# PSUM placement and ordering of the key-value sums per head pair in the linear-attention part

A Trainium2 kernel in raw Bass, reviewed for correctness before it was run.

## The reference

~~~python
import numpy as np
import jax
import jax.numpy as jnp
def _softmax(x, axis=-1):
    return jax.nn.softmax(x, axis=axis)
def _gelu(x):
    return jax.nn.gelu(x, approximate=True)
def _silu(x):
    return jax.nn.silu(x)
def _sigmoid(x):
    return jax.nn.sigmoid(x)
def _layernorm(x, axis=-1, eps=1e-05):
    m = jnp.mean(x, axis=axis, keepdims=True)
    v = jnp.var(x, axis=axis, keepdims=True)
    return (x - m) / jnp.sqrt(v + eps)
def _scatter_add(tgt, idx, src, axis=0):
    return tgt.at[idx].add(src)
def _segment_sum(src, seg, n):
    return jax.ops.segment_sum(src, seg, n)
kernel_name = 'mk_gps_d1_gnn_r8_9b73bc'
def setup_inputs(seed: int=0):
    np.random.seed(seed)
    _w = jnp.asarray
    def _rec_inputs():
        import jax
        import jax.numpy as jnp
        _gk = jax.random.key(seed)
        x = -0.0003929 + 0.9999 * jax.random.normal(jax.random.fold_in(_gk, 1), (1250, 512), jnp.float32)
        _s = jax.random.randint(jax.random.fold_in(_gk, 2), (10000,), 0, 1250, jnp.int32)
        _d = jax.random.randint(jax.random.fold_in(_gk, 3), (10000,), 0, 1250, jnp.int32)
        _loop = jnp.arange(1250, dtype=jnp.int32)
        src = jnp.concatenate([_s, _d, _loop])
        dst = jnp.concatenate([_d, _s, _loop])
        _o = jnp.argsort(dst, stable=True)
        src = src[_o]
        dst = dst[_o]
        return (x, src, dst)
    x, src, dst = _rec_inputs()
    def _L0_gnn_setup():
        import jax, jax.numpy as jnp
        import numpy as np
        N_NODES = 4096
        N_EDGES = 32768
        D = 512
        NUM_EXPERTS = 4
        TOP_K = 2
        LAYERS = 2
        key = jax.random.key(seed)
        ks = jax.random.split(key, 8)
        x = jax.random.normal(ks[0], (N_NODES, D), dtype=jnp.float32)
        edge_index = jax.random.randint(ks[1], (2, N_EDGES), 0, N_NODES, dtype=jnp.int64)
        s = 1.0 / np.sqrt(D)
        gate_W = jax.random.uniform(ks[2], (D, NUM_EXPERTS), jnp.float32, -s, s)
        gate_b = jax.random.uniform(ks[3], (NUM_EXPERTS,), jnp.float32, -s, s)
        Wl = jax.random.uniform(ks[4], (NUM_EXPERTS, LAYERS, D, D), jnp.float32, -s, s)
        bl = jax.random.uniform(ks[5], (NUM_EXPERTS, LAYERS, D), jnp.float32, -s, s)
        Wr = jax.random.uniform(ks[6], (NUM_EXPERTS, LAYERS, D, D), jnp.float32, -s, s)
        return {'x': x, 'gate_W': gate_W, 'gate_b': gate_b, 'Wl': Wl, 'bl': bl, 'Wr': Wr, 'edge_index': edge_index}
    _L0_gnn_all = _L0_gnn_setup()
    _L0_gnn_in = {k: v for k, v in _L0_gnn_all.items() if k in ('gate_W', 'gate_b', 'Wl', 'bl', 'Wr')}
    del _L0_gnn_all
    def _L0_mix_setup():
        import jax, jax.numpy as jnp
        import numpy as np
        DIM = 512
        HEADS = 8
        DIM_HEAD = 64
        INNER = HEADS * DIM_HEAD
        key = jax.random.key(seed)
        k1, k2, k3, k4 = jax.random.split(key, 4)
        x = jax.random.normal(k1, (4, 1024, DIM), dtype=jnp.float32)
        w_qkv = jax.random.normal(k2, (DIM, 3 * INNER), dtype=jnp.float32) / np.sqrt(DIM)
        w_out = jax.random.normal(k3, (INNER, DIM), dtype=jnp.float32) / np.sqrt(INNER)
        b_out = jax.random.normal(k4, (DIM,), dtype=jnp.float32) * 0.01
        return {'x': x, 'w_qkv': w_qkv, 'w_out': w_out, 'b_out': b_out}
    _L0_mix_all = _L0_mix_setup()
    _L0_mix_in = {k: v for k, v in _L0_mix_all.items() if k in ('w_qkv', 'w_out', 'b_out')}
    del _L0_mix_all
    def _L0_ffn_setup():
        import jax, jax.numpy as jnp
        import numpy as np
        D_MODEL = 512
        D_FF = 512
        N_EXPERTS = 16
        TOP_K = 3
        BATCH, SEQ = (1, 256)
        def _swiglu(combined):
            gate, up = jnp.split(combined, 2, axis=-1)
            return jax.nn.silu(gate) * up
        key = jax.random.key(seed)
        ks = jax.random.split(key, 6)
        x = jax.random.normal(ks[0], (BATCH, SEQ, D_MODEL), dtype=jnp.float32)
        gate_w = 0.01 * jax.random.normal(ks[1], (N_EXPERTS, D_MODEL), dtype=jnp.float32)
        expert_bias = jnp.zeros((N_EXPERTS,), dtype=jnp.float32)
        shared_gate_up = 0.02 * jax.random.normal(ks[2], (2 * D_FF, D_MODEL), dtype=jnp.float32)
        shared_down = 0.02 * jax.random.normal(ks[3], (D_MODEL, D_FF), dtype=jnp.float32)
        expert_gate_up = 0.02 * jax.random.normal(ks[4], (N_EXPERTS, 2 * D_FF, D_MODEL), dtype=jnp.float32)
        expert_down = 0.02 * jax.random.normal(ks[5], (N_EXPERTS, D_MODEL, D_FF), dtype=jnp.float32)
        return {'x': x, 'gate_w': gate_w, 'expert_bias': expert_bias, 'shared_gate_up': shared_gate_up, 'shared_down': shared_down, 'expert_gate_up': expert_gate_up, 'expert_down': expert_down}
    _L0_ffn_all = _L0_ffn_setup()
    _L0_ffn_in = {k: v for k, v in _L0_ffn_all.items() if k in ('gate_w', 'expert_bias', 'shared_gate_up', 'shared_down', 'expert_gate_up', 'expert_down')}
    del _L0_ffn_all
    return {'x': x, 'src': src, 'dst': dst, 'L0_gnn_gate_W': _L0_gnn_in['gate_W'], 'L0_gnn_gate_b': _L0_gnn_in['gate_b'], 'L0_gnn_Wl': _L0_gnn_in['Wl'], 'L0_gnn_bl': _L0_gnn_in['bl'], 'L0_gnn_Wr': _L0_gnn_in['Wr'], 'L0_mix_w_qkv': _L0_mix_in['w_qkv'], 'L0_mix_w_out': _L0_mix_in['w_out'], 'L0_mix_b_out': _L0_mix_in['b_out'], 'L0_ffn_gate_w': _L0_ffn_in['gate_w'], 'L0_ffn_expert_bias': _L0_ffn_in['expert_bias'], 'L0_ffn_shared_gate_up': _L0_ffn_in['shared_gate_up'], 'L0_ffn_shared_down': _L0_ffn_in['shared_down'], 'L0_ffn_expert_gate_up': _L0_ffn_in['expert_gate_up'], 'L0_ffn_expert_down': _L0_ffn_in['expert_down']}
def reference(x, src, dst, L0_gnn_gate_W, L0_gnn_gate_b, L0_gnn_Wl, L0_gnn_bl, L0_gnn_Wr, L0_mix_w_qkv, L0_mix_w_out, L0_mix_b_out, L0_ffn_gate_w, L0_ffn_expert_bias, L0_ffn_shared_gate_up, L0_ffn_shared_down, L0_ffn_expert_gate_up, L0_ffn_expert_down):
    import jax
    import jax.numpy as jnp
    def _L0_gnn_ref(x, gate_W, gate_b, Wl, bl, Wr, edge_index):
        import jax, jax.numpy as jnp
        import numpy as np
        N_NODES = 4096
        N_EDGES = 32768
        D = 512
        NUM_EXPERTS = 4
        TOP_K = 2
        LAYERS = 2
        n = x.shape[0]
        src, dst = (edge_index[0], edge_index[1])
        gates = jax.nn.softmax(x @ gate_W + gate_b, axis=-1)
        top_v, top_i = jax.lax.top_k(gates, TOP_K)
        deg = jax.ops.segment_sum(jnp.ones((src.shape[0],), x.dtype), dst, num_segments=n)
        inv_deg = jnp.where(deg > 0, 1.0 / jnp.maximum(deg, 1.0), 0.0)[:, None]
        def sage_conv(h, W_l, b_l, W_r):
            aggr = jax.ops.segment_sum(h[src], dst, num_segments=n) * inv_deg
            return aggr @ W_l + b_l + h @ W_r
        expert_outs = []
        for e in range(NUM_EXPERTS):
            h = x
            for l in range(LAYERS):
                h = sage_conv(h, Wl[e, l], bl[e, l], Wr[e, l])
                h = jax.nn.relu(h)
            expert_outs.append(h)
        expert_outputs = jnp.stack(expert_outs, axis=1)
        sel = jnp.take_along_axis(expert_outputs, top_i[:, :, None], axis=1)
        out = jnp.sum(sel * top_v[:, :, None], axis=1)
        return out
    def _L0_mix_ref(x, w_qkv, w_out, b_out):
        import jax, jax.numpy as jnp
        import numpy as np
        DIM = 512
        HEADS = 8
        DIM_HEAD = 64
        INNER = HEADS * DIM_HEAD
        b, n, d = x.shape
        qkv = x @ w_qkv
        q, k, v = jnp.split(qkv, 3, axis=-1)
        def to_heads(t):
            return t.reshape(b, n, HEADS, DIM_HEAD).transpose(0, 2, 1, 3)
        q, k, v = map(to_heads, (q, k, v))
        q = jax.nn.elu(q) + 1.0
        k = jax.nn.elu(k) + 1.0
        kv = jnp.einsum('bhnd,bhnm->bhdm', k, v)
        z = 1.0 / (jnp.einsum('bhnd,bhd->bhn', q, k.sum(axis=2)) + 1e-06)
        out = jnp.einsum('bhnd,bhdm->bhnm', q, kv) * z[..., None]
        out = out.transpose(0, 2, 1, 3).reshape(b, n, INNER)
        return out @ w_out + b_out
    def _L0_ffn_ref(x, gate_w, expert_bias, shared_gate_up, shared_down, expert_gate_up, expert_down):
        import jax, jax.numpy as jnp
        import numpy as np
        D_MODEL = 512
        D_FF = 512
        N_EXPERTS = 16
        TOP_K = 3
        BATCH, SEQ = (1, 256)
        def _swiglu(combined):
            gate, up = jnp.split(combined, 2, axis=-1)
            return jax.nn.silu(gate) * up
        B, S, D = x.shape
        xf = x.reshape(-1, D)
        shared_out = _swiglu(xf @ shared_gate_up.T) @ shared_down.T
        logits = xf @ gate_w.T
        affinity = jax.nn.sigmoid(logits)
        routing_scores = affinity + expert_bias
        _, sel = jax.lax.top_k(routing_scores, TOP_K)
        sel_aff = jnp.take_along_axis(affinity, sel, axis=1)
        gating = sel_aff / (sel_aff.sum(axis=-1, keepdims=True) + 1e-09)
        combined = jnp.einsum('td,efd->tef', xf, expert_gate_up)
        hidden = _swiglu(combined)
        expert_out = jnp.einsum('tef,edf->ted', hidden, expert_down)
        sel_out = jnp.take_along_axis(expert_out, sel[:, :, None], axis=1)
        routed_out = jnp.einsum('tk,tkd->td', gating, sel_out)
        out = shared_out + routed_out
        return out.reshape(B, S, D)
    edge_index = jnp.stack([src, dst])
    xn = _layernorm(x, axis=-1)
    x = x + _L0_gnn_ref(xn, L0_gnn_gate_W, L0_gnn_gate_b, L0_gnn_Wl, L0_gnn_bl, L0_gnn_Wr, edge_index) + _L0_mix_ref(xn[None], L0_mix_w_qkv, L0_mix_w_out, L0_mix_b_out)[0]
    x = x + _L0_ffn_ref(_layernorm(x, axis=-1)[None], L0_ffn_gate_w, L0_ffn_expert_bias, L0_ffn_shared_gate_up, L0_ffn_shared_down, L0_ffn_expert_gate_up, L0_ffn_expert_down)[0]
    return x
_drawn_inputs = setup_inputs
def setup_inputs(seed=0):
    import zlib
    import numpy as np
    out = dict(_drawn_inputs(seed))
    spreads = {'L0_ffn_expert_bias': (0.0, 0.742)}
    factors = {'L0_gnn_gate_b': 4.764, 'L0_gnn_bl': 5.527, 'L0_mix_b_out': 5.965, 'L0_ffn_gate_w': 8.992}
    for name, (base, spread) in spreads.items():
        noise = np.random.default_rng([zlib.crc32(name.encode()), seed]).standard_normal(out[name].shape)
        drawn = base * np.exp(spread * noise) if base else spread * noise
        out[name] = jnp.asarray(drawn.astype(out[name].dtype))
    for name, factor in factors.items():
        out[name] = (out[name] * factor).astype(out[name].dtype)
    return out
~~~

## The kernel before

This version passed the check below.

Parts that the change does not touch are left out, as marked.

~~~python
import math
from contextlib import ExitStack
import concourse.bass as bass
from concourse import mybir
from concourse.alu_op_type import AluOpType as ALU
F32, F32R, BF16 = mybir.dt.float32, mybir.dt.float32r, mybir.dt.bfloat16
I16, I32, U32 = mybir.dt.int16, mybir.dt.int32, mybir.dt.uint32
ACT = mybir.ActivationFunctionType
AX = mybir.AxisListType
P = 128
N, D, E = 1250, 512, 21250
NT = math.ceil(N / P)
NP = NT * P
LAST = N - (NT - 1) * P
KD = D // P
CHUNKS = [(0, 428), (428, 426), (854, 426)]
EPS = 1e-5
X_TILES = 3
ET = math.ceil(E / P)
EFULL = E // P
ETAIL = E - EFULL * P
WIN = 32
NW = NP // WIN
VISITS = 6
LONG = 3 * NW
ETP = ET + VISITS
KEY = NP + WIN
WC = NT * WIN
PAIR_AFTER_Q = {2: 0, 4: 1, 6: 2, 8: 3, 10: 4, 11: 5}
PAIR_AFTER_K = {2: 8, 5: 12, 8: 16}
PAIR_AFTER_V = {0: 6, 1: 7, 2: 9, 3: 10, 4: 11, 5: 13, 6: 14, 7: 15, 8: 17, 9: 18}
PAIR_AFTER_DEN = 19
O_AFTER = {5: 0, 6: 1, 7: 2, 9: 3, 10: 4, 11: 5}
DEN = 72
GE = 4
GSEL = 2
GTILES = (GSEL * N + GE * P) // P
AROW = NP + 16
INV, COEF = NP, NP + 1
ROWS = N + P
K2 = 2 * KD
W2_AFTER = {4: (0,), 5: (1,), 6: (2, 3), 7: (4, 5), 8: (6, 7)}
HP = 4
VW = 130
NE, TOPK, FF = 16, 3, 512
GU = 2 * FF
ROUTED = (TOPK * N + NE * P) // P
TILES = NT + ROUTED
ROW = 528
GCOL, SCOL, TCOL = D, D + 4, D + 8
WB = GU // P + D // P
RB = 4
PREP_BANKS = (3, 4, 6, 7)
PRING = len(PREP_BANKS)
SHARED_APART = 3
DUMP = N
LIVE_OF, LIVE_N = NE + 1, 2 * NE + 1
def program(nc, x, src, dst, gate_w, gate_b, wl, bl, wr, w_qkv, w_out, b_out, ffn_gate, ffn_bias,
# ... lines 59 to 61 left out
    def at(name, shape, dtype, offset):
        return nc.alloc_sbuf_tensor_at(name, shape, dtype, offset=base + offset)
    size = {F32: 4, F32R: 4, BF16: 2, I16: 2, I32: 4, U32: 4}
    place = [0]
    def here(name, shape, dtype):
# ... lines 67 to 71 left out
        assert base + place[0] <= nc.sbuf_usable_end, (name, place[0])
        return t
    ident = here("ident", [P, P], F32)
    valid = here("valid", [P, NT], F32)
# ... lines 76 to 88 left out
    X = here("X", [P, NT, D], F32)
    XN = here("XN", [P, NT, D], F32)
    XT = here("XT", [P, KD, NP], F32)
    AT = here("AT", [P, NT, NP], I16)
    R0 = place[0]
    XN_L = at("XN_L", [P, NT, D], F32R, X0 + NT * D * 4)
    K = here("K", [P, NT, D], F32)
    V0 = place[0]
    V = here("V", [P, NT, HP, VW], F32)
    QT = here("QT", [P, KD, NP], F32)
    W0 = place[0]
    WQKV = here("WQKV", [P, KD, 3 * D], F32)
    WO = [at(f"WO{s}", [P, KD, D], t, W0 + m * KD * D * 4)
          for s, t, m in (("", F32, 1), ("H", F32R, 0), ("L", F32R, 1))]
    QH = at("QH", [P, KD, NP], F32R, V0)
    QL = at("QL", [P, KD, NP], F32R, W0 - KD * NP * 4)
    expo = [here(f"expo{i}", [P, 512], F32) for i in range(3)]
    KVB = here("KVB", [P, HP, P], F32)
    KS = here("KS", [P, HP, 3 * DEN], F32)
# ... lines 108 to 149 left out
    GL = at("GL", [P, NT, D], F32R, X0 + NT * D * 4)
    XN_H = at("XN_H", [P, NT, D], F32R, R0)
    place[0] = R0
    GH = here("GH", [P, NT, D], F32R)
    AXT = here("AXT", [P, KD, NP], F32)
# ... lines 155 to 182 left out
    GUW = [here(f"GUW{s}", [P, 2, KD, GU], F32R) for s in "HL"]
    DNW = [here(f"DNW{s}", [P, 2, KD, D], F32R) for s in "HL"]
# ... lines 185 to 199 left out
    XR = here("XR", [P, NT, ROW], F32)
# ... lines 201 to 212 left out
    M = here("M", [P, NT + 1, NE], F32)
# ... lines 214 to 219 left out
    cnt = here("cnt", [P, 6, NE], F32)
    cnt_i = here("cnt_i", [P, NE], I32)
    live = here("live", [P, 4, NE], F32)
    io16p = here("io16p", [P, NE], F32)
    which = here("which", [P, 2, NE, NE], F32)
    upper = here("upper", [P, P], F32)
    ones2 = here("ones2", [P, P], F32)
    B = [ctx.enter_context(nc.psum_tensor(f"B{i}", [P, 512], F32)) for i in range(8)]
    counts = nc.dram_tensor("counts", [ROWS, AROW], F32, kind="Internal").ap()
    hidden = nc.dram_tensor("hidden", [ROWS, D], F32, kind="Internal").ap()
    chosen_ids = nc.dram_tensor("chosen_ids", [(GTILES + 2) * P, 16], U32, kind="Internal").ap()
    slots = nc.dram_tensor("slots", [(TILES + 1) * P, ROW], F32, kind="Internal").ap()
    def sem(name):
        return ctx.enter_context(nc.semaphore(name))
    ready = {n: sem(n) for n in (
        "x_zero", "edge_fill", "edge_in", "wqkv_in", "small_in", "consts", "chain", "pool_chain",
        "edge_keys", "edge_pe", "edge_bounds", "bounds_out", "xn_done", "var_done", "std_done",
        "xt_pe", "xt_done", "lg_pe", "ex_max", "ex_exp",
        "q_pe", "ft_relu", "q_exp", "q_done", "k_pe", "k_exp", "k_done", "v_pe", "v_done", "kv_pe", "kv_done",
        "at_pe", "den_pe", "den_done", "at_factor", "at_whole", "at_h", "at_done", "wo_h", "wo_l", "o_pe", "o_done", "mix_setup",
        "hot_ready", "lhot_ready", "long_pe", "long_done", "at_ready", "win_pe", "win_done",
        "bias_added", "xn_h", "xn_l", "conv_done", "conv_l", "ag_low_pe", "ag_pe", "ag_inv", "ag_scaled", "ag_tpe", "ag_done",
        "gm_made", "gm_sel", "gm_rank", "gm_slots", "gs_fill", "gs_put", "gs_in",
        "ar_pe", "ar_h", "ar_d", "ar_made", "x_out", "w1_in", "w2_in", "w1_h", "w1_l", "w2_h", "w2_l", "b1_in", "b2_in",
        "hs_h", "hs_l", "l1_pe", "t_done", "gh_done", "gl_done",
        "ar_in", "ow_in", "cv_pe", "cv_h", "cv_d", "cv_l", "ag2_pe", "ag2_s", "agt_pe", "agt_h", "agt_l",
        "owt_pe", "owt_h", "owt_l", "pr_pe", "ep_read", "ep_done", "meta_ok", "g_chain", "g_idx", "y2_added",
        "f_lg", "f_lgdone", "f_lgt", "f_aff", "f_sel", "f_rank", "f_slots", "f_ranked",
        "fill_made", "f_consts", "f_filled", "f_small", "f_placed", "fgt_pe", "fgt_done",
        "prep_pe", "prep_h", "prep_l", "xg_in", "xt_tpe", "xt_h", "xt_l", "gate_pe", "up_pe",
        "sig_done", "hid_done", "h_tpe", "ht_h", "ht_l", "dn_pe", "y_done", "y_added", "y_free", "meta_done",
        "t_chain", "xg_read", "waited",
    )}
    x_in = [sem(f"x_in{i}") for i in range(NT // X_TILES + 1)]
    t_out = [sem(f"t_out{i}") for i in range(2)]
    raw_in = [sem(f"raw_in{i}") for i in range(WB // RB)]
    S = ready
    block = ctx.enter_context(nc.Block())
    def cols(n):
        return slice(n * P, (n + 1) * P)
    def wait_first(eng, name, value):
        eng.wait_ge(S[name], value)
        eng.sem_inc(S["waited"], 1)
    def tiles_of(eng, e):
        s = eng.value_load(gn_i[0:1, e:e + 1], min_val=e, max_val=GTILES - GE + e)
        n = eng.value_load(gn_i[0:1, GE + e:GE + e + 1], min_val=1, max_val=NT)
        return s, n
    def tiles_made(eng):
        s, n = tiles_of(eng, GE - 1)
        return eng.snap(s + n, min_val=GE, max_val=GTILES)
    def tile_counter(eng, name):
        count = eng.alloc_register(name)
        eng.reg_mov(count, 0)
        return count
    def tiles_before(eng, count, e):
        return eng.snap(count, min_val=e, max_val=GTILES - GE + e)
    def chosen_tiles(eng, count, e, n, tile, between=lambda: None):
        tile(tiles_before(eng, count, e), True)
        eng.reg_add(count, count, 1)
        between()
        with eng.If(n > 1):
            with eng.Fori(1, n):
                tile(eng.snap(count, min_val=e + 1, max_val=GTILES - GE + e), False)
                eng.reg_add(count, count, 1)
    def counts_banks():
        return [(B[5][:, :], 0, 4), (B[6][:, :], 4, 4), (B[7][:, 0:2 * P], 8, 2)]
    def routed_tile(eng, count):
        eng.reg_add(count, count, 1)
        return eng.snap(count, min_val=1, max_val=ROUTED + 1)
    def bank4(b):
        return B[b][:, :].rearrange("p (k n) -> p k n", k=KD)
    def live_experts(eng):
        return eng.value_load(nt_i[0:1, LIVE_N:LIVE_N + 1], min_val=TOPK, max_val=NE)
    def experts(eng, tile, between=lambda i: None):
        for i in range(NT - 1):
            tile(0, False, i + 1)
            if i < SHARED_APART:
                between(i)
        eng.wait_ge(S["f_slots"], 1)
        tile(0, True)
        live_n = live_experts(eng)
        with eng.Fori(1, live_n) as e:
            n = eng.value_load(nt_i[0:1, bass.ds(e, 1)], min_val=1, max_val=NT)
            tile(e, True)
            with eng.If(n > 1):
                with eng.Fori(1, n):
                    tile(e, False)
        n = eng.value_load(nt_i[0:1, bass.ds(live_n, 1)], min_val=1, max_val=NT)
        with eng.Fori(0, n):
            tile(live_n, False)
    @block.sync
    def _(sp):
        for t0 in range(0, NT - 1, X_TILES):
            sp.dma_start(X[:, t0:t0 + X_TILES, :],
                         x[t0 * P:(t0 + X_TILES) * P, :].rearrange("(t p) d -> p t d", p=P)).then_inc(x_in[t0 // X_TILES], 16)
        sp.wait_ge(S["x_zero"], 1)
        sp.dma_start(X[0:LAST, NT - 1, :], x[(NT - 1) * P:N, :]).then_inc(x_in[-1], 16)
        sp.wait_ge(S["edge_fill"], 1)
        for k, t in enumerate((dst, src)):
            sp.dma_start(e_raw[:, 0, k, :], t[0:P * P].rearrange("(t p) -> t p", p=P)).then_inc(S["edge_in"], 16)
            sp.dma_start(e_raw[0:EFULL - P, 1, k, :],
                         t[P * P:EFULL * P].rearrange("(t p) -> t p", p=P)).then_inc(S["edge_in"], 16)
            sp.dma_start(e_raw[EFULL - P:EFULL - P + 1, 1, k, 0:ETAIL],
                         t[EFULL * P:E].rearrange("(t p) -> t p", t=1)).then_inc(S["edge_in"], 16)
        sp.dma_start(WQKV[:, :, :], w_qkv.rearrange("(k p) n -> p k n", p=P)).then_inc(S["wqkv_in"], 16)
        sp.wait_ge(S["fill_made"], 1)
        sp.dma_start(out[DUMP:DUMP + P, :], fill[:, 0:D]).then_inc(S["f_filled"], 16)
        for r0, c0, c1, t in [(NP, 0, D, counts), (NP, D, 2 * D, counts), (NP, 2 * D, AROW, counts), (NP, 0, D, hidden)]:
            sp.dma_start(t[r0:ROWS, c0:c1], fill[0:ROWS - NP, 0:c1 - c0]).then_inc(S["gs_fill"], 16)
        per = 8
        for t in range(NT, TILES + 1, per):
            n = min(per, TILES + 1 - t)
            sp.dma_start(slots[t * P:(t + n) * P, :].rearrange("(t p) c -> p t c", p=P),
                         fill[:, :].unsqueeze(1).to_broadcast([P, n, ROW])).then_inc(S["f_filled"], 16)
        sp.wait_ge(S["k_pe"], NT)
        sp.wait_ge(S["v_pe"], NT)
        sp.dma_start(WO[0][:, :, :], w_out.rearrange("(k p) n -> p k n", p=P)).then_inc(S["wqkv_in"], 16)
        def first_weights(e):
            for k, t in ((0, wr), (KD, wl)):
                sp.dma_start(W1R[:, k:k + KD, :], t[e, 0].rearrange("(k p) n -> p k n", p=P)).then_inc(S["w1_in"], 16)
        def second_weights(e):
            for k, t in ((0, wr), (KD, wl)):
                sp.dma_start(W2R[:, k:k + KD, :], t[e, 1].rearrange("(k p) n -> p k n", p=P)).then_inc(S["w2_in"], 16)
        def row_bias(dest, e, m, name):
            sp.dma_start(dest[:, :], bl[e, m, :].partition_broadcast(P)).then_inc(S[name], 16)
        sp.wait_ge(S["o_pe"], NT)
        first_weights(0)
        sp.wait_ge(S["o_done"], NT)
        sp.dma_start(out[0:(NT - 1) * P, :].rearrange("(t p) d -> p t d", p=P), X[:, 0:NT - 1, :]).then_inc(S["x_out"], 16)
# ... lines 349 to 401 left out
        def expert_at(j):
            return sp.value_load(nt_i[0:1, bass.ds(LIVE_OF + j, 1)], min_val=0, max_val=NE - 1)
        def raw_blocks(e, r):
            w = ex_gu[bass.ds(e, 1), r * RB * P:(r + 1) * RB * P, :] if r < 2 else ex_dn[bass.ds(e, 1)]
# ... lines 406 to 639 left out
    def _(act):
# ... lines 641 to 647 left out
        def window_pair(p):
            for w in (2 * p, 2 * p + 1):
                act.wait_ge(S["win_pe"], w + 1)
                act.activation(AT[:, :, w * WIN:(w + 1) * WIN],
                               B[6 + w % 2][:, 0:WC].rearrange("p (a w) -> p a w", a=NT), ACT.Copy).then_inc(S["win_done"], 1)
        def below(dest, bank, n, done_sem):
            act.activation(dest, bank, ACT.Relu, scale=-1.0).then_inc(S["ft_relu"], 1)
            act.wait_ge(S["ft_relu"], n + 1)
            act.activation(dest, dest, ACT.Exp, scale=-1.0).then_inc(S[done_sem], 1)
        for n in range(12):
            c, w = CHUNKS[n // KD]
            act.wait_ge(S["q_pe"], n + 1)
            if n >= 2:
                act.wait_ge(S["q_done"], n - 1)
            below(expo[n % 2][:, 0:w], B[n % 2][:, 0:w], n, "q_exp")
            if n in PAIR_AFTER_Q:
# ... lines 664 to 666 left out
        for i in range(NT):
            act.wait_ge(S["k_pe"], i + 1)
            if i < 2:
                act.wait_ge(S["q_done"], 11 + i)
            else:
                act.wait_ge(S["k_done"], i - 1)
# ... lines 673 to 684 left out
        act.activation(WO[1][:, :, :], WO[0][:, :, :], ACT.Copy).then_inc(S["wo_h"], 1)
        window_pair(PAIR_AFTER_DEN)
        act.wait_ge(S["kv_pe"], HP)
        for n in range(NT):
# ... lines 689 to 841 left out
    def _(dve):
# ... lines 843 to 912 left out
        T = B[2][:, :].rearrange("p (g k t) -> p g k t", g=2, k=2)
# ... lines 914 to 932 left out
        link(dve.tensor_reduce(bounds_i[:, LONG:LONG + 1], row_d[:, :], AX.X, ALU.max))
        dve.sem_inc(S["bounds_out"], 1)
        def feature(n, dest, e_tile, bank, exp_sem, done_sem):
            dve.wait_ge(S[exp_sem], n + 1)
            dve.scalar_tensor_tensor(dest, bank, 0.0, e_tile, op0=ALU.max, op1=ALU.add).then_inc(S[done_sem], 1)
        def one_hots(slot, v, tile_col, window):
            dve.tensor_scalar(low1[:, slot, v, :], iota_low[:, :], lowT[:, tile_col], None, ALU.is_equal)
            return dve.tensor_scalar(key1[:, slot, v, :], iota_key[:, :], keyT[:, tile_col],
                                     neg_win[:, window], ALU.subtract, ALU.is_equal)
        def hot_pair(p):
            for w in (2 * p, 2 * p + 1):
                lo = dve.value_load(bounds_i[0:1, w:w + 1], min_val=0, max_val=ET - 1)
                if w >= 2:
                    dve.wait_ge(S["win_pe"], w - 1)
                for v in range(VISITS):
                    one_hots(w % 2, v, bass.ds(lo + v, 1), slice(w, w + 1)).then_inc(S["hot_ready"], 1)
        def gate_maximum():
            dve.wait_ge(S["lg_pe"], NT)
            dve.wait_ge(S["mix_setup"], 1)
            link(dve.tensor_tensor(lg[:, :, 0:GE], B[5][:, 0:NT * GE].rearrange("p (t e) -> p t e", e=GE),
                                   gb[:, :].unsqueeze(1).to_broadcast([P, NT, GE]), ALU.add))
            link(dve.tensor_reduce(lt[:, 0, :], lg[:, :, 0:GE], AX.X, ALU.max))
            link(dve.tensor_tensor(lg[:, :, 0:GE], lg[:, :, 0:GE], lt[:, 0, :].unsqueeze(2).to_broadcast([P, NT, GE]),
                                   ALU.subtract))
            dve.sem_inc(S["ex_max"], 1)
        def gate_softmax():
            dve.wait_ge(S["ex_exp"], 1)
            link(dve.tensor_reduce(lt[:, 1, :], lg[:, :, 0:GE], AX.X, ALU.add))
            link(dve.reciprocal(lt[:, 2, :], lt[:, 1, :]))
            link(dve.tensor_tensor(lg[:, :, 0:GE], lg[:, :, 0:GE], lt[:, 2, :].unsqueeze(2).to_broadcast([P, NT, GE]),
                                   ALU.mult))
            for i in range(NT):
                last = dve.max(top8[:, i, :], lg[:, i, :])
            link(last)
            for i in range(NT):
                last = dve.max_index(idx8[:, i, :], top8[:, i, :], lg[:, i, :])
            link(last)
        def gate_choice():
            link(dve.tensor_copy(idxf[:, :, :], idx8[:, :, :]))
            for k in range(GSEL):
                link(dve.tensor_tensor(pick4[:, k, :, :], idxf[:, :, k:k + 1].to_broadcast([P, NT, GE]),
                                       io8[:, 0:GE].unsqueeze(1).to_broadcast([P, NT, GE]), ALU.is_equal))
            link(dve.tensor_tensor(M4[:, 0:NT, :], pick4[:, 0, :, :], pick4[:, 1, :, :], ALU.add))
            link(dve.tensor_tensor(coef[:, :, :], M4[:, 0:NT, :], lg[:, :, 0:GE], ALU.mult))
        for n in range(12):
            (c, w), j = CHUNKS[n // KD], n % KD
            feature(n, QT[:, j, c:c + w], expo[n % 2][:, 0:w], B[n % 2][:, 0:w], "q_exp", "q_done")
            if n == 1:
                hot_pair(0)
            if n in PAIR_AFTER_Q:
                hot_pair(PAIR_AFTER_Q[n] + 1)
        gate_maximum()
        for i in range(NT):
            feature(i, K[:, i, :], expo[i % 2][:, :], B[2 + i % 2][:, :], "k_exp", "k_done")
            if i == 0:
                dve.wait_ge(S["small_in"], 16 * 3)
            last = dve.tensor_tensor(X[:, i, :], X[:, i, :], bo[:, :], ALU.add)
            if i == NT - 1:
                last.then_inc(S["bias_added"], 1)
            if i in PAIR_AFTER_K:
                hot_pair(PAIR_AFTER_K[i] + 1)
            hot_pair(PAIR_AFTER_V[i] + 1)
        for h in range(HP):
            dve.wait_ge(S["kv_pe"], h + 1)
            b = B[6 + h % 2]
            for m, r in enumerate((slice(0, 64), slice(64, P))):
                dve.tensor_copy(KVB[r, h, r], b[r, r])
                of = 2 * h + m
                last = dve.tensor_copy(KS[r, h, of:of + 2 * (DEN + 32) + 1:DEN + 32], b[r, P:P + 1].to_broadcast([64, 3]))
            last.then_inc(S["kv_done"], 1)
            if h == 1:
                dve.wait_ge(S["wo_h"], 1)
                dve.tensor_tensor(WO[2][:, :, :], WO[0][:, :, :], WO[1][:, :, :].bitcast(F32), ALU.subtract)\
                    .then_inc(S["wo_l"], 1)
        def at_low(n):
            (c, w), h = CHUNKS[n // HP], n % HP
            dve.wait_ge(S["at_h"], n + 1)
            dve.tensor_tensor(QL[:, h, c:c + w], expo[n % 3][:, 0:w], QH[:, h, c:c + w].bitcast(F32), ALU.subtract)\
                .then_inc(S["at_done"], 1)
        dve.wait_ge(S["den_pe"], 1)
        link(dve.tensor_scalar(den[:, :], B[5][0:DEN, 0:CHUNKS[0][1]], 1e-6, None, ALU.add))
        dve.reciprocal(den[:, :], den[:, :]).then_inc(S["den_done"], 1)
        long = dve.value_load(bounds_i[0:1, LONG:LONG + 1], min_val=0, max_val=ETP)
        def windows_done():
            dve.wait_ge(S["win_done"], NW)
            with dve.If(long > 0):
                more = dve.alloc_register("dve_more")
                dve.reg_mov(more, 1)
                with dve.Fori(0, NW) as w:
                    at = dve.value_load(bounds_i[0:1, bass.ds(w + NW, 1)], min_val=VISITS, max_val=ETP - 1)
                    end = dve.value_load(bounds_i[0:1, bass.ds(w + 2 * NW, 1)], min_val=VISITS, max_val=ETP - 1)
                    with dve.If(end > at):
                        with dve.Fori(at, end) as t:
                            m = dve.snap(more, min_val=1, max_val=NW * ET)
                            one_hots(0, 0, bass.ds(t, 1), bass.ds(w, 1)).then_inc(S["lhot_ready"], 1)
                            dve.wait_ge(S["long_pe"], m)
                            part = AT[:, :, bass.ds(w * WIN, WIN)]
                            dve.tensor_tensor(part, part, B[6][:, 0:WC].rearrange("p (a w) -> p a w", a=NT), ALU.add)\
                                .then_inc(S["long_done"], 1)
                            dve.wait_ge(S["long_done"], m)
                            dve.reg_add(more, more, 1)
            dve.sem_inc(S["at_ready"], 1)
        def expert_ranks():
            link(dve.tensor_tensor(M4[:, 0:NT, :], M4[:, 0:NT, :], valid[:, :].unsqueeze(2).to_broadcast([P, NT, GE]), ALU.mult))
            link(dve.memset(pref4[:, 0, :], 0.0))
            for i in range(1, NT):
                link(dve.tensor_tensor(pref4[:, i, :], pref4[:, i - 1, :], M4[:, i - 1, :], ALU.add))
            link(dve.tensor_tensor(M4[:, NT, :], pref4[:, NT - 1, :], M4[:, NT - 1, :], ALU.add))
            dve.sem_inc(S["gm_sel"], 1)
        def residual(i):
            if i == O_AFTER[11]:
                windows_done()
            dve.wait_ge(S["o_pe"], i + 1)
            if i == 0:
                dve.wait_ge(S["bias_added"], 1)
            dve.tensor_tensor(X[:, i, :], X[:, i, :], B[4 + i % 2][:, :], ALU.add).then_inc(S["o_done"], 1)
        for n in range(12):
            (c, w), h = CHUNKS[n // HP], n % HP
            dve.wait_ge(S["at_pe"], n + 1)
            r = expo[n % 3][:, 0:w]
            dve.wait_ge(S["at_factor"], n + 1)
            dve.tensor_tensor(r, B[n % 2][:, 0:w], r, ALU.mult).then_inc(S["at_whole"], 1)
            if n >= 1:
                at_low(n - 1)
            if n - 1 in O_AFTER:
                residual(O_AFTER[n - 1])
            if n >= 2:
                dve.wait_ge(S["xn_h"], n - 1)
                dve.tensor_tensor(XN_L[:, n - 2, :], XN[:, n - 2, :], XN_H[:, n - 2, :].bitcast(F32), ALU.subtract)\
# ... lines 1062 to 1074 left out
        def rest(dest, source, high):
            return dve.tensor_tensor(dest, source, high.bitcast(F32), ALU.subtract)
        def w1_low(e, k):
            dve.wait_ge(S["w1_h"], e * K2 + k + 1)
# ... lines 1079 to 1214 left out
        def low_part(dest_l, dest_h, bank, done_sem):
            return dve.tensor_tensor(dest_l, bank, dest_h.bitcast(F32), ALU.subtract).then_inc(S[done_sem], 1)
        for q in range(WB):
            dve.wait_ge(S["prep_h"], q + 1)
# ... lines 1219 to 1223 left out
        STEPS = 8
        def gates(n, c, shared=None):
            def row(c0, c1):
                return xg[:, c0:c1] if shared is None else XR[:, shared, c0:c1]
            def step(k, ins):
                ins.then_inc(S["t_chain"], 1)
# ... lines 1230 to 1355 left out
    def _(pe):
        def product(bank, pairs, start=True, stop=True):
            todo = []
            for a, b in pairs:
# ... lines 1360 to 1363 left out
            for n, (a, b) in enumerate(todo):
                last = pe.matmul(bank, a, b, start=start and n == 0, stop=stop and n == len(todo) - 1)
            return last
        pe.wait_ge(S["consts"], 1)
        for i in range(NT):
# ... lines 1369 to 1372 left out
                last = pe.transpose(B[i % 2][:, cols(k)], XN[:, i, cols(k)], ident[:, :])
            last.then_inc(S["xt_pe"], 1)
        pe.wait_ge(S["edge_keys"], 1)
        pe.wait_ge(S["consts"], 1)
        T = B[2][:, :].rearrange("p (g k t) -> p g k t", g=2, k=2)
        for g, n in ((0, P), (1, ET - P)):
            pe.transpose(T[:, g, 0, 0:n], e_f[0:n, g, 3, :], ident[0:n, 0:n])
            pe.transpose(T[:, g, 1, 0:n], e_f[0:n, g, 1, :], ident[0:n, 0:n])
            for k in range(2):
                c = k * ET + g * P
                last = pe.matmul(B[3][0:NW, c:c + n], e_mm[0:n, g, k:k + 1].to_broadcast([n, NW]), ident[0:n, 0:n],
                                 start=True, stop=True)
        last.then_inc(S["edge_pe"], 1)
        pe.wait_ge(S["xt_done"], NT)
        def gate_logits(i):
            product(B[5][:, i * GE:(i + 1) * GE], [(XT[:, k, cols(i)], gw[:, k, :]) for k in range(KD)])\
                .then_inc(S["lg_pe"], 1)
        def window_bounds():
            pe.wait_ge(S["edge_bounds"], 1)
            for k in range(3):
                last = pe.matmul(B[4][0:1, k * NW:(k + 1) * NW], lohi[:, 2 + k:3 + k], ident[0:NW, 0:NW],
                                 start=True, stop=True)
            last.then_inc(S["edge_pe"], 1)
        def window_pair(p):
            for w in (2 * p, 2 * p + 1):
                lo_h, b = w % 2, B[6 + w % 2][:, 0:WC]
                if w >= 2:
                    pe.wait_ge(S["win_done"], w - 1)
                for v in range(VISITS):
                    pe.wait_ge(S["hot_ready"], w * VISITS + v + 1)
                    last = pe.matmul(b, low1[:, lo_h, v, :], key1[:, lo_h, v, :], start=v == 0, stop=v == VISITS - 1)
                last.then_inc(S["win_pe"], 1)
        pe.wait_ge(S["wqkv_in"], 16)
        for n in range(12):
            (c, w), j = CHUNKS[n // KD], n % KD
            if n >= 2:
                pe.wait_ge(S["q_done"], n - 1)
            product(B[n % 2][:, 0:w], [(WQKV[:, k, cols(j)], XT[:, k, c:c + w]) for k in range(KD)])\
                .then_inc(S["q_pe"], 1)
            if n == 0:
                window_bounds()
                pe.wait_ge(S["small_in"], 16 * 3)
            elif n <= NT:
                gate_logits(n - 1)
            if n in PAIR_AFTER_Q:
                window_pair(PAIR_AFTER_Q[n])
        pe.wait_ge(S["bounds_out"], 1)
        for i in range(NT):
            if i >= 2:
                pe.wait_ge(S["k_done"], i - 1)
            product(B[2 + i % 2][:, :], [(XT[:, k, cols(i)], WQKV[:, k, D:2 * D]) for k in range(KD)])\
                .then_inc(S["k_pe"], 1)
            if i in PAIR_AFTER_K:
                window_pair(PAIR_AFTER_K[i])
            if i >= 2:
                pe.wait_ge(S["v_done"], i - 1)
            elif i == 1:
                pe.wait_ge(S["ex_max"], 1)
            product(B[4 + i % 2][:, :], [(XT[:, k, cols(i)], WQKV[:, k, 2 * D:3 * D]) for k in range(KD)])\
                .then_inc(S["v_pe"], 1)
            window_pair(PAIR_AFTER_V[i])
        pe.wait_ge(S["k_done"], NT)
        pe.wait_ge(S["v_done"], NT)
        pe.wait_ge(S["mix_setup"], 1)
        pe.wait_ge(S["win_done"], 2 * PAIR_AFTER_DEN)
        for h in range(HP):
            if h >= 2:
                pe.wait_ge(S["kv_done"], h - 1)
            product(B[6 + h % 2][:, 0:P + 1], [(K[:, i, cols(h)], V[:, i, h, 0:P + 1]) for i in range(NT)])\
                .then_inc(S["kv_pe"], 1)
        pe.wait_ge(S["kv_done"], HP)
        for chunk, (c, w) in enumerate(CHUNKS):
            for h in range(HP):
                last = pe.matmul(B[5][0:DEN, 0:w], KS[:, h, chunk * DEN:(chunk + 1) * DEN], QT[:, h, c:c + w],
                                 start=chunk == 0 and h == 0, stop=chunk == 2 and h == HP - 1, skip_group_check=True)
        last.then_inc(S["den_pe"], 1)
        window_pair(PAIR_AFTER_DEN)
        def output_rows(i):
            if i == 0:
                pe.wait_ge(S["wo_l"], 1)
            pe.wait_ge(S["at_done"], HP * sum(c < (i + 1) * P for c, w in CHUNKS))
            if i >= 2:
                pe.wait_ge(S["o_done"], i - 1)
            product(B[4 + i % 2][:, :], [((QH[:, h, cols(i)], QL[:, h, cols(i)]), (WO[1][:, h, :], WO[2][:, h, :]))
                                         for h in range(HP)]
                    ).then_inc(S["o_pe"], 1)
        for n in range(12):
            (c, w), h = CHUNKS[n // HP], n % HP
            if n >= 2:
                pe.wait_ge(S["at_whole"], n - 1)
            product(B[n % 2][:, 0:w], [(KVB[:, h, :], QT[:, h, c:c + w])])
            if n == 0:
                pe.wait_ge(S["mix_setup"], 2)
                pe.wait_ge(S["den_done"], 1)
            product(B[2 + n % 2][:, 0:w], [(heads[:, n // HP, h, :], den[:, 0:w])]).then_inc(S["at_pe"], 1)
            if n in O_AFTER:
                output_rows(O_AFTER[n])
        long = pe.value_load(bounds_i[0:1, LONG:LONG + 1], min_val=0, max_val=ETP)
        with pe.If(long > 0):
            more = pe.alloc_register("pe_more")
            pe.reg_mov(more, 1)
            with pe.Fori(0, NW) as w:
                at = pe.value_load(bounds_i[0:1, bass.ds(w + NW, 1)], min_val=VISITS, max_val=ETP - 1)
                end = pe.value_load(bounds_i[0:1, bass.ds(w + 2 * NW, 1)], min_val=VISITS, max_val=ETP - 1)
                with pe.If(end > at):
                    with pe.Fori(at, end):
                        pe.wait_ge(S["lhot_ready"], pe.snap(more, min_val=1, max_val=NW * ET))
                        pe.matmul(B[6][:, 0:WC], low1[:, 0, 0, :], key1[:, 0, 0, :], start=True, stop=True)\
                            .then_inc(S["long_pe"], 1)
                        pe.reg_add(more, more, 1)
        for i in range(O_AFTER[11] + 1, NT):
            output_rows(i)
        def count_rows(i):
            def one(counts, a, stop):
                bank, a0, _ = next(b for b in counts_banks() if b[1] <= a < b[1] + b[2])
                return pe.matmul(bank[:, cols(a - a0)], counts[:, a, :], ident_r[:, :],
                                 start=counts is not aconv_low and a == a0, stop=stop, skip_group_check=True)
            pe.wait_ge(S["conv_done"], i + 1)
            if i >= 1:
                pe.wait_ge(S["ar_h"], i)
                pe.wait_ge(S["ar_d"], i)
            for a in range(NT - 1):
                one(aconv[i % 2], a, False)
            with pe.If(long > 0):
                pe.wait_ge(S["conv_l"], i + 1)
                for a in range(NT):
                    last = one(aconv_low, a, False)
                if i == 0:
                    last.then_inc(S["ag_low_pe"], 1)
            one(aconv[i % 2], NT - 1, True).then_inc(S["ar_pe"], 1)
        def summed(bank, counts, high, low, begun=False, between=lambda a: None, stop=True, parts=range(NT)):
            for a in parts:
                between(a)
                for m, part in enumerate((high, low)):
                    last = pe.matmul(bank, counts[:, a, :], part[:, a, :], start=not begun and a == 0 and m == 0,
                                     stop=stop and a == NT - 1 and m == 1, skip_group_check=True)
            return last
        def low_summed(bank, counts, high):
            for a in range(NT):
                last = pe.matmul(bank, counts[:, a, :], high[:, a, :], start=False, stop=False, skip_group_check=True)
            return last
        def transpose_rows_out(i):
            pe.wait_ge(S["ag_scaled"], i + 1)
# ... lines 1516 to 1522 left out
        for i in range(NT):
# ... lines 1524 to 1545 left out
            if i == 2:
                pe.wait_ge(S["gm_sel"], 1)
                pe.wait_ge(S["gm_made"], 1)
                product(B[2][:, 0:NT * GE], [(upper4[:, :], M4[:, 0:NT, :].rearrange("p t e -> p (t e)")),
                                             (ones4[:, :], pref4[:, :, :].rearrange("p t e -> p (t e)"))])
                product(B[2][:, NT * GE:(NT + 1) * GE], [(ones4[:, :], M4[:, NT, :])]).then_inc(S["gm_rank"], 1)
        transpose_rows_out(NT - 1)
        pe.sem_inc(S["owt_pe"], 1)
# ... lines 1554 to 1569 left out
        def second_layer(rows, k0, begun):
            for k in range(KD):
                for n, (a, b) in enumerate(((0, 0), (0, 1), (1, 0))):
                    last = pe.matmul(B[0][:, :], rows[a][:, k, :], W2[b][:, k0 + k, :], start=not begun and k == 0 and n == 0,
                                     stop=begun and k == KD - 1 and n == 2, skip_group_check=True)
            return last
        def summed_product(g, e):
            pe.wait_ge(S["w2_l"], e * K2 + K2)
# ... lines 1578 to 1640 left out
        def logits(i):
# ... lines 1642 to 1644 left out
            if i >= 1:
                pe.wait_ge(S["f_lgdone"], i)
            product(B[5][0:NE, 0:P], [(fgT[:, k, :], xft[i % 2][:, k, :]) for k in range(KD)])\
                .then_inc(S["f_lg"], 1)
        def shared_block(q):
# ... lines 1650 to 1690 left out
        def split_product(bank, rows, weights, after):
            for k in range(KD):
# ... lines 1693 to 1695 left out
                if k < KD - 1:
                    after(k)
            return last
        def down(g, after=lambda k: None):
            pe.wait_ge(S["ht_l"], g + 1)
# ... lines 1701 to 1733 left out
        def between(i):
            if i != SHARED_APART - 1:
                return
            pe.wait_ge(S["f_sel"], 1)
            product(B[3][:, 0:NT * NE], [(upper[:, :], M[:, 0:NT, :].rearrange("p t e -> p (t e)")),
                                         (ones2[:, :], pref[:, :, :].rearrange("p t e -> p (t e)"))])
            product(B[3][:, NT * NE:(NT + 1) * NE], [(ones2[:, :], M[:, NT, :])]).then_inc(S["f_rank"], 1)
        experts(pe, tile, between)
        down(pe.snap(tile_no, min_val=NT + TOPK, max_val=TILES))
    ctx.close()
_INS = ["x", "src", "dst", "L0_gnn_gate_W", "L0_gnn_gate_b", "L0_gnn_Wl", "L0_gnn_bl", "L0_gnn_Wr",
        "L0_mix_w_qkv", "L0_mix_w_out", "L0_mix_b_out", "L0_ffn_gate_w", "L0_ffn_expert_bias",
        "L0_ffn_shared_gate_up", "L0_ffn_shared_down", "L0_ffn_expert_gate_up", "L0_ffn_expert_down"]
def kernel(**inputs):
# ... lines 1748 to 1752 left out
    for name in _INS:
        a = np.ascontiguousarray(inputs[name])
        arrays[f"in_{name}"] = a
        args.append(nc.dram_tensor(f"in_{name}", a.shape, mybir.dt.from_np(a.dtype), kind="ExternalInput").ap())
    args.append(nc.dram_tensor("out_rows", (N + P, D), F32, kind="ExternalOutput").ap())
    program(nc, *args)
    r = run_bass_kernel_spmd(nc, [arrays], core_ids=[0])
    return r.results[0]["out_rows"][0:N]
~~~

## The change

The four key-value products of the attention part no longer share banks 6 and 7 with the edge-window products. `head_sums` places them in banks 0 and 1, two to a bank at columns 0 and 256, so each of the four has its own columns. The tensor engine can then run all four products without waiting for the vector engine to drain one, and without waiting for the last window copies. Banks 0 and 1 are free once the query features are done, which the new wait on `q_done` states.

~~~diff
--- before.py
+++ after.py
@@ -280,8 +280,10 @@
         with eng.If(n > 1):
             with eng.Fori(1, n):
                 tile(eng.snap(count, min_val=e + 1, max_val=GTILES - GE + e), False)
                 eng.reg_add(count, count, 1)
+    def head_sums(h):
+        return B[h // 2][:, (h % 2) * 2 * P:(h % 2) * 2 * P + P + 1]
     def counts_banks():
         return [(B[5][:, :], 0, 4), (B[6][:, :], 4, 4), (B[7][:, 0:2 * P], 8, 2)]
     def routed_tile(eng, count):
         eng.reg_add(count, count, 1)
@@ -993,9 +995,9 @@
                 hot_pair(PAIR_AFTER_K[i] + 1)
             hot_pair(PAIR_AFTER_V[i] + 1)
         for h in range(HP):
             dve.wait_ge(S["kv_pe"], h + 1)
-            b = B[6 + h % 2]
+            b = head_sums(h)
             for m, r in enumerate((slice(0, 64), slice(64, P))):
                 dve.tensor_copy(KVB[r, h, r], b[r, r])
                 of = 2 * h + m
                 last = dve.tensor_copy(KS[r, h, of:of + 2 * (DEN + 32) + 1:DEN + 32], b[r, P:P + 1].to_broadcast([64, 3]))
@@ -1433,13 +1435,11 @@
             window_pair(PAIR_AFTER_V[i])
         pe.wait_ge(S["k_done"], NT)
         pe.wait_ge(S["v_done"], NT)
         pe.wait_ge(S["mix_setup"], 1)
-        pe.wait_ge(S["win_done"], 2 * PAIR_AFTER_DEN)
+        pe.wait_ge(S["q_done"], 12)
         for h in range(HP):
-            if h >= 2:
-                pe.wait_ge(S["kv_done"], h - 1)
-            product(B[6 + h % 2][:, 0:P + 1], [(K[:, i, cols(h)], V[:, i, h, 0:P + 1]) for i in range(NT)])\
+            product(head_sums(h), [(K[:, i, cols(h)], V[:, i, h, 0:P + 1]) for i in range(NT)])\
                 .then_inc(S["kv_pe"], 1)
         pe.wait_ge(S["kv_done"], HP)
         for chunk, (c, w) in enumerate(CHUNKS):
             for h in range(HP):
~~~

## The check

The check is the build for the chip, then a run in the instruction-level simulator with its race detector on. The run must end, and the outputs must be finite and agree with the reference within bounds. The ways it can end:

A. it passes
B. a data race: two accesses to the same memory (SBUF, PSUM or DRAM) that nothing orders, a PSUM bank conflict among them
C. a semaphore race: a wait that different increments can meet, or an increment or clear that is not ordered with a wait and can change what the wait sees
D. deadlock or hang: instructions wait on each other for ever, whether the build finds the cycle, the simulator stops, or the run times out
E. NaN or inf turns up in an output or on the way
F. wrong values: finite, but they differ from the reference by more than the check allows
G. a read of memory that was never written or still holds another tile's data, or an access out of bounds
H. the build refuses the kernel: no space, an operand or instruction that the hardware rules do not allow, or a check of the builder such as low-precision accumulation
I. the chip stops the program with an error

## The review, before the run

**Placement.** `head_sums(h)` gives h=0 bank 0 columns 0..128, h=1 bank 0 columns 256..384, h=2 bank 1 columns 0..128, and h=3 bank 1 columns 256..384. All fit in 512 fp32 columns and no two overlap. The result is an access pattern that is sliced again as `b[r, r]` and `b[r, P:P + 1]`. `count_rows` already slices a bank's pattern again with `bank[:, cols(a - a0)]`, so this form builds.

**Earlier users of banks 0 and 1.** The query products wrote `B[n % 2]`. ACT read them in `below`, and DVE read them last in `feature`, which increments `q_done`. There are twelve increments and `pe.wait_ge(S["q_done"], 12)` waits for all of them. Safe.

**Later users.** The attention products for n=0 and n=1 write banks 0 and 1 with no wait of their own. `pe.wait_ge(S["kv_done"], HP)` comes before them and needs all four DVE trips. Safe.

**Banks 6 and 7.** The removed `win_done` wait protected only the head products there. `window_pair(PAIR_AFTER_DEN)` still waits `win_done` 37 and 38 for windows 38 and 39. Those counts cover windows 36 and 37, the last users of those banks. Safe.

**Counts and deadlock.** `kv_pe` gets four increments and DVE waits 1 to 4. `kv_done` gets four increments and PE waits 4. PE now waits less than before. DVE's `wo_h` wait at h=1 depends on ACT, which reaches that copy without needing `kv_pe`. No cycle.

**Accumulation bits.** Head 1's first matmul has start set and clears the written-bits of bank 0, but not its data. Head 0's group is closed by then and never accumulates again. `gate_logits` already puts ten closed groups into one bank in the same way. Values are unaffected.

**PE write against DVE read inside one bank.** This place deserves the least trust. After head 0, PE increments `kv_pe` to 1 and goes straight on to head 1. The old `kv_done` wait inside the loop is gone.

DVE passes `dve.wait_ge(S["kv_pe"], h + 1)` at 1 and issues four `tensor_copy` instructions that read `B[0]` on partitions 0..63 and 64..127. Meanwhile PE issues ten fp32 matmuls into `B[0][:, 256:385]` on all 128 partitions. No semaphore orders head 0's reads against head 1's writes. The same holds for heads 2 and 3 in bank 1.

The columns are disjoint, but the Trainium skill's PSUM page says that two engines in the same bank and 32-partition quadrant collide whatever columns they touch. It says a PE write against a VectorE read has to be guarded by bank.

The old code kept this rule. Heads alternated between banks 6 and 7, and head h waited for `kv_done` of head h-2, so DVE read one bank while PE wrote the other. The other visible double buffers (q, k, v, windows, output rows) also alternate whole banks.

Timing gives no protection. DVE must finish `hot_pair(19)` first, which takes roughly the length of one head product. Its four short copies then fall inside a head product several times as long. Even if DVE came late for head 0, the `kv_pe` wait before its head 2 reads is met just when PE starts head 3 in the same bank. A detector that goes by ordering alone sees the pair regardless of timing.

Separate banks 0 to 3 would have avoided this, since `k_done` at NT already frees banks 2 and 3. Waiting for the first head's copies before starting the second head of a bank would also have avoided it.

**Numerics.** The operands, order and dtypes are the same as before. If the detector compared only bytes, the result would be right.

Chances: A 13%, B 80%, C 1%, D 1%, E 0.5%, F 1.5%, G 1%, H 1%, I 1%.

Forecast: B.

## The result

The version failed with a data race.

~~~text
PsumBankConflict: PSUM bank conflict (core 0): DVE READ(B0) and the earlier PE WRITE(B0) both use PSUM bank 0, partitions 0-31, and nothing orders them: the earlier instruction is PE instruction #467 and engine DVE is only synchronized with PE instructions through #457. Two engines may not access one 2048-byte PSUM bank within the same 32-partition quadrant at the same time, reads included and whether or not their bytes overlap (here partitions 0-127 on PE and 0-63 on DVE): the bank is one single-ported RAM per partition and the hardware does not arbitrate. On trn2 the NEFF runs to completion and NRT reports TRAINIUM_NC_ERROR_TYPE_PSUM_COLLISION (NRT_EXEC_COMPLETED_WITH_ERR, code 1004), a colliding read can return corrupted data and a colliding Activation or DVE write is mostly dropped; measured for every pairing of a PE write, an Activation read or write and a DVE read or write in one block, clean across quadrants and across banks. Order the two with a semaphore wait, or put them on different banks. (neuron-cc's scheduler fences such pairs, in a pass concourse does not run; Tile serializes the accesses to each PSUM bank.)
Prior Instruction I-10126 :  PE Matmult out=[dt.float32@B0_set+256:[[512, 128], [1, 129]]] in=[dt.float32@V_69_set+4810:[[5200, 128], [1, 129]], dt.float32@K_68_set+4736:[[5120, 128], [1, 128]]] start_tensor_calc=False stop_tensor_calc=True tile_size=(128, 128) tile_position=(0, 0)  update:S[kv_pe]++1
Current Instruction I-6438 : DVE TensorCopy wait:S[kv_pe]>=1 out=[dt.float32@KVB_80_set:[[512, 64], [1, 64]]] in=[dt.float32@B0_set:[[512, 64], [1, 64]]] 
~~~

## The repair

A later version passed the same check. Against the failing version:

~~~diff
--- before.py
+++ after.py
@@ -276,19 +276,19 @@
     def chosen_tiles(eng, count, e, n, tile, between=lambda: None):
         tile(tiles_before(eng, count, e), True)
         eng.reg_add(count, count, 1)
         between()
         with eng.If(n > 1):
             with eng.Fori(1, n):
                 tile(eng.snap(count, min_val=e + 1, max_val=GTILES - GE + e), False)
                 eng.reg_add(count, count, 1)
     def head_sums(h):
-        return B[h // 2][:, (h % 2) * 2 * P:(h % 2) * 2 * P + P + 1]
+        return B[h][:, 0:P + 1]
     def counts_banks():
         return [(B[5][:, :], 0, 4), (B[6][:, :], 4, 4), (B[7][:, 0:2 * P], 8, 2)]
     def routed_tile(eng, count):
         eng.reg_add(count, count, 1)
         return eng.snap(count, min_val=1, max_val=ROUTED + 1)
     def bank4(b):
         return B[b][:, :].rearrange("p (k n) -> p k n", k=KD)
     def live_experts(eng):
         return eng.value_load(nt_i[0:1, LIVE_N:LIVE_N + 1], min_val=TOPK, max_val=NE)
~~~

## Why

`head_sums` put two heads into one PSUM bank: heads 0 and 1 in `B[0]` at columns 0 and 256, heads 2 and 3 in `B[1]`. The same change removed `pe.wait_ge(S["kv_done"], h - 1)` from the head loop. PE therefore runs all four products with nothing between them that waits for DVE.

DVE is released for head 0 by `dve.wait_ge(S["kv_pe"], h + 1)` at the value 1, which is the increment on head 0's last matmul. It then reads `B[0]` with `dve.tensor_copy(KVB[r, h, r], b[r, r])`. That wait says nothing about head 1, whose matmuls PE issues next into the same bank.

The report fits this to the instruction.

- The PE write goes to `B0_set+256`, with K at +4736 and V at +4810. A K row tile has 512 elements, so 4736 = 9·512 + 128, which is i=9, h=1. A V row tile has 4·130 = 520 elements, so 4810 = 9·520 + 130, again i=9, h=1. It is the last matmul of head 1, which agrees with `stop_tensor_calc=True` and the `kv_pe` increment.
- DVE is synchronized "through #457" and the write is #467. The difference is ten, the number of matmuls in one head (`for i in range(NT)`). So #457 is head 0's last matmul and #458 to #467 are head 1.
- The DVE instruction waits `S[kv_pe]>=1` and reads `B0_set` from offset 0 on 64 partitions. It is the first copy of head 0.

The columns 0..63 and 256..384 do not overlap. The rule goes by bank and 32-partition quadrant, and partitions 0-63 lie inside the PE write's 0-127.

The old code was safe because heads alternated between banks 6 and 7. The removed wait also held head h until head h-2 had been drained from the same bank.

The repair is the single line `return B[h][:, 0:P + 1]`. Each head now has a bank to itself, so DVE reads of head h never meet PE writes of another head in that bank. PE still needs no wait inside the loop.

Banks 2 and 3 are now used as well. They are free because `pe.wait_ge(S["k_done"], NT)` stands before the loop, and DVE's `feature` is the last reader of the key products. `pe.wait_ge(S["q_done"], 12)` still covers banks 0 and 1. The next writes to banks 0 to 3 are the attention products, which come after `pe.wait_ge(S["kv_done"], HP)`.

This is a cure: the shared resource is gone, and the detector is not merely silenced. The repair changes no other line.

The run stopped at heads 0 and 1. The code gives heads 2 and 3 in `B[1]` the same unordered pair, but no run shows it. The report also does not settle whether the two accesses overlapped in time, since it rests on missing order.

## On a chip

It could do harm. The Trainium skill's page "PSUM — Partial Sum Buffer" says that a TensorE write and a VectorE read in one bank and quadrant at the same time end in status 1004 even at disjoint columns, and that the read mostly returns wrong data, which here would go into `KVB` and `KS`. This needs the two to overlap in time on the chip, which nothing shown settles.

## The review in hindsight

The review was right about both the letter and the place. The deciding step was to ask what DVE's wait covers: "No semaphore orders head 0's reads against head 1's writes." It did not let the disjoint columns close the question, and it compared the change with the old alternation of banks 6 and 7 and the removed `kv_done` wait. It also named separate banks 0 to 3 with the right reason, `k_done` at NT, and the repair did exactly that.

One argument was weaker than it reads. "Its four short copies then fall inside a head product several times as long" is an estimate with no timing behind it. The tool names head 1's last matmul as the earlier instruction and DVE's first copy of head 0 as the current one, which does not bear the estimate out. The forecast did not need it, because the review also said that the missing order is enough.

## What to carry to other kernels

When a change packs several matmul results into one PSUM bank, check order by bank and 32-partition quadrant. Disjoint columns do not make a PE write and a DVE read safe. When a wait inside a producer loop is removed, find for each consumer wait all the later producer writes that nothing orders after the consumer's reads, and see whether any of them goes to the same bank. If spare banks are already free through an existing wait, one bank per result removes this conflict between the results and keeps the producer free-running; check also that the next writers of those banks wait for the consumer's reads.
